# A change to a kernel

A Trainium2 kernel in raw Bass. Each change is traced through the code before it is run; then its result is given, and at the end why.

## The inputs

From the reference program:

~~~python
kernel_name = 'mk_seq_postln_d1_jaxref_r8_668b85'
~~~

The reference program's inputs, by name, type and shape:

~~~text
L0_attn_x: float32 [1, 2048, 128]
L0_attn_q_proj_weight: float32 [128, 128]
L0_attn_k_proj_weight: float32 [128, 128]
L0_attn_v_proj_weight: float32 [128, 128]
L0_attn_o_proj_weight: float32 [128, 128]
L0_ffn_ln1_w: float32 [128]
L0_ffn_ln1_b: float32 [128]
L0_ffn_w_qkv: float32 [128, 384]
L0_ffn_w_proj: float32 [128, 128]
L0_ffn_ln2_w: float32 [128]
L0_ffn_ln2_b: float32 [128]
L0_ffn_gate_w: float32 [128, 8]
L0_ffn_gate_b: float32 [8]
L0_ffn_w1: float32 [8, 128, 512]
L0_ffn_w2: float32 [8, 512, 128]
~~~

## The kernel

This version passes the check below. Parts that the changes do not touch are left out, as marked.

~~~python
from contextlib import ExitStack
import numpy as np
import concourse.bass as bass
from concourse import mybir
ALU = mybir.AluOpType
ACT = mybir.ActivationFunctionType
AX = mybir.AxisListType
F32 = mybir.dt.float32
BF16 = mybir.dt.bfloat16
F32R = mybir.dt.float32r
U32 = mybir.dt.uint32
I32 = mybir.dt.int32
S = 2048
D = 128
H = 16
DK = D // H
E = 8
HID = 4 * D
EPS = 1e-5
THETA = 10000.0
P = 128
NP = 2
ROWS = NP * NP * DK
BLK = 512
NB = S // BLK
TB = BLK // P
G = 4
HG = H // G
PAIRS = H // 2
SCALE = float(1.0 / np.sqrt(DK))
VW = DK + 1
NSUB = 32
LOWS = H * NSUB // P
LEAD = 4
KEPT = 3
OLD = (NB - 1) * TB
RDMA = 16 * HG
SHIFT = {1: 0.0, 2: 58.0}
OVER = 72.0
BELOW = 66.0
TS = 32
NT = 24
ROUNDS = NT * TS // P
SORTED = NT * TS
UP_AT = (25, 31, 38, 44, 50, 57)
TURN_AT = (29, 36, 42, 48, 54, 61)
DOWN_AT = (33, 40, 46, 53, 59, 63)
SORTED_AT = (22, 23)
TANH_AT = {at + 1: r for r, at in enumerate(UP_AT)}
SLOTS = 3
TURN_STEP = 3
PREP_AT = (
# ... lines 53 to 59 left out
def steps_of(causal, qb):
    return TB * (qb + 1) if causal else S // P
def run_list():
    found, t = [], 0
    for a in (1, 2):
        for qb in range(NB):
            T = steps_of(a == 1, qb)
            spans = [(g, 0, T) for g in range(G)]
            if a == 2 and qb == 0:
                spans = [(0, 0, OLD), (1, 0, OLD), (0, OLD, T), (1, OLD, T), (2, 0, T), (3, 0, T)]
            at = 0
# ... lines 71 to 75 left out
RUNS = run_list()
def runs_in(a, qb):
    return [r for r in RUNS if (r["a"], r["qb"]) == (a, qb)]
def first_step(a, qb):
    return runs_in(a, qb)[0]["t0"] if qb < NB else RUNS[-1]["t0"] + S // P if a == 2 else first_step(2, 0)
def side_order(up, turn, down):
    ops = [(at, name, r) for name, places in (("up", up), ("turn", turn), ("down", down)) for r, at in enumerate(places)]
    return [(SORTED_AT[n], "sorted", n) for n in range(2)] + sorted(ops)
IN_SHADE = side_order(UP_AT, TURN_AT, DOWN_AT)
AT_END = side_order(*(range(first, first + 6 * ROUNDS, 6) for first in (30, 38, 43)))
OPS = len(IN_SHADE)
def taken(b, name, r):
    if b < NB - 1:
        return b * OPS + 1 + [(n, q) for _, n, q in IN_SHADE].index((name, r))
    order = [(n, q) for _, n, q in AT_END]
    return b * OPS + sum(n != "up" for n, _ in order[:order.index((name, r)) + 1])
def issued(b, name, r):
    return b * OPS + 1 + [(n, q) for _, n, q in (IN_SHADE if b < NB - 1 else AT_END)].index((name, r))
def general_tiles(a, qb):
    banks = qb + 1 if a == 1 else NB
    return banks, sum(b + 1 if a == 1 else NB for b in range(qb))
def build(nc, xT_d, x_d, wa_d, wo_d, wqkv_d, wproj_d, ln1w_d, ln1b_d, ln2w_d, ln2b_d, gw_d, gb_d,
          w1_d, w2_d, cos_d, sin_d, ident_d, blk_d, cmask_d, iota_d, kc_d, out_d):
    ctx = ExitStack()
    with ctx:
        def sb(name, shape, dt=F32):
            return ctx.enter_context(nc.sbuf_tensor(name, shape, dt))
        def sem(name):
            return ctx.enter_context(nc.semaphore(name))
        KA = sb("key_rows", [P, G * S], F32R)
        QA = sb("query_rows", [P, 2 * G * BLK], F32R)
        QS = sb("query_rows_apart", [P, P], F32R)
# ... lines 108 to 113 left out
        V = sb("values", [P, (S // P) * H * VW])
        V2 = sb("values_2", [P, (S // P) * H * VW])
        Pr = sb("probs", [P, KEPT, HG, BLK])
        xn = sb("x_rows", [P, S // P, D])
        early = sb("early_late", [P, 3 * S])
        xT, cos, sin = (early[:, n * S:(n + 1) * S] for n in range(3))
        cmask = early[:, S:S + BLK + 3 * P]
        zsl = early[:, 0:SORTED].rearrange("p (r d) -> p r d", d=D)
        yS = zsl
        W2 = early[:, S:3 * S]
        wa = sb("w_attn1", [P, 5 * D])
        wo = sb("w_out1", [P, D])
        wqkv = sb("w_attn2", [P, 3 * D])
        wproj = sb("w_out2", [P, D])
        qa = sb("q_work", [P, BLK])
        qr = sb("q_rotated", [P, BLK])
        ka = sb("k_work", [P, BLK])
        kr = sb("k_rotated", [P, BLK])
        accs, attT = qr, kr
        half = sb("sums_so_far", [P, 2, BLK])
        gen_p, gen_pT, gen_att = half[:, 0, :], half[:, 1, :], kr
        sqk = sb("squares_blockdiag", [P, 3 * BLK + H * NSUB], BF16)
        sq = sqk[:, 0:3 * BLK].rearrange("p (n t) -> p n t", n=3)
        kblk = sqk[:, 3 * BLK:]
        tg = sqk[:, 0:4 * BLK].bitcast(F32).rearrange("p (n t) -> p n t", n=2)
        zb = sb("z_rows", [P, TB, D])
        att = sb("attn_rows", [P, TB, D])
        hT = sb("h_cols", [P, BLK])
        yb = wa[:, 0:TB * D].rearrange("p (i d) -> p i d", i=TB)
        xg = [early[:, 2 * BLK:3 * BLK], qa[:, :]]
        hTs2 = ka
        w1s = [stage[:, g, :] for g in range(4)]
        w2s = [stage[:, 4 + g, :] for g in range(3)] + [early[:, 3 * BLK:4 * BLK]]
        def w2_of(b, r):
            if b < NB - 1 or r % 2 == 0:
                return w2s
            return [V[:, g * HID:(g + 1) * HID] for g in range(4)]
        def w1_of(b, r):
            if b < NB - 1 or r == 3:
                return w1s
            if r == 2:
                return [V2[:, g * HID:(g + 1) * HID] for g in range(4)]
            return [Pr[:, r % 2, g, :] for g in range(4)]
        def sorted_cols(n):
            return hT[:, :] if n == 0 else early[:, SORTED:SORTED + SORTED - BLK]
        def slots(t):
            at = t * TS
            return sorted_cols(at // BLK)[:, at % BLK:at % BLK + TS]
# ... lines 162 to 164 left out
        before = sb("before", [P, P])
# ... lines 166 to 180 left out
        flags = sb("flags", [1, 4], I32)
        st = sb("ln_stats", [P, TB, 6])
        mv = sb("ln_meanvar", [P, TB, 2])
        nw = sb("ln_newton", [P, 7, TB])
# ... lines 185 to 199 left out
        ints = sb("slot_numbers", [P, 64], I32)
        dest, owner = ints[:, 0:TB], ints[0:1, 16:16 + NT]
        z_sorted = nc.dram_tensor("z_sorted", (SORTED, D), F32, kind="Internal").ap()
        y_sorted = nc.dram_tensor("y_sorted", (SORTED, D), F32, kind="Internal").ap()
        k_scratch = nc.dram_tensor("k_scratch", (2, NP, NP, DK, H, S), F32, kind="Internal").ap()
        q_scratch = nc.dram_tensor("q_scratch", (2, NP, NP, DK, H, S), F32, kind="Internal").ap()
        ps = ctx.enter_context(nc.psum_tensor("ps", [P, 8, BLK], F32))
        sums, ps7 = ps[:, 6, :], ps[:, 7, :]
        ps7r = ps7.rearrange("p (i d) -> p i d", i=TB)
        ld_a, ld_w, ld_x, ld_e, ld_c = (sem(n) for n in ("ld_a", "ld_w", "ld_x", "ld_e", "ld_cmask"))
        ld_b = [sem(f"ld_b{b}") for b in range(NB)]
        ld_m, ld_k, z_clear = sem("ld_m"), sem("ld_k"), sem("z_clear")
        init, zeros_set = sem("init"), sem("zeros_set")
        dch, pch = sem("dve_chain"), sem("pool_chain")
        S_set, exp, pv, evac_done, recip, pt, normed, cut_done = (
            sem(n) for n in ("scores", "exp", "values_mm", "sums_taken", "recip", "turned", "normed", "cut"))
        att_set, post_t, post_e, post_p, post_x = (sem(n) for n in ("att_set", "post_t", "post_e", "post_p", "post_x"))
        diag_set, bound_mm, bound_taken, ok_set, ok_mm, flag = (
            sem(n) for n in ("bound_diag_set", "bound_mm", "bound_taken", "ok_set", "ok_mm", "flag"))
        A = {}
        for a in (1, 2):
            s = {}
            for n in ("q_proj", "k_proj", "v_proj", "q_taken", "k_taken", "v_taken", "q_split", "k_split",
                      "sq_q", "sq_k", "nk_mm", "nk_max", "nq_mm", "nq_taken"):
                s[n] = sem(f"a{a}_{n}")
            for n in ("staged", "scored", "masked", "max", "exp", "turned", "copied", "summed", "unit", "att"):
                s["gen_" + n] = sem(f"a{a}_gen_{n}")
            A[a] = s
        k_out = [sem(f"k_out{b}") for b in range(NB)]
        q_out = [sem(f"q_out{b}") for b in range(NB)]
        k_rows = [sem(f"k_rows{b}") for b in range(NB)]
        k_early = [sem(f"k_rows_early{g}") for g in range(G)]
        k_late, mask_free, gen_passed = sem("k_rows_late"), sem("cmask_free"), sem("general_passed")
        q_rows = [sem(f"q_rows{n}") for n in range(2)]
        for n in ("k_sum", "q_sum", "q_cut"):
            A[1][n] = sem(f"a1_{n}")
        z, zT, hTs, kbd, low_mm, low_taken = (
            sem(n) for n in ("a2_z", "a2_zT", "a2_hT", "k_blockdiag_set", "low_mm", "low_taken"))
        m_z, m_zT, m_h, m_g, m_oh, m_rank, m_dest, m_owner = (
            sem(f"m_{n}") for n in ("z", "zT", "h", "g", "oh", "rank", "dest", "owner"))
        m_w1, m_w2, m_x = sem("m_w1_staged"), sem("m_w2_staged"), sem("m_x_taken")
        m_sent, m_sorted, m_side, m_taken, m_arg, m_tanh, m_hid, m_stored, m_back, m_out, m_done = (
            sem(f"m_{n}") for n in ("rows_sent", "rows_sorted", "side_mm", "side_taken", "tanh_arg", "tanh", "hid",
                                    "y_stored", "y_back", "out", "done"))
        def side_bank(b, k):
            return 7 if b < NB - 1 else 7 - k % 4
        def score_banks(t, p):
            at = 2 * ((2 * t + p) % SLOTS)
            return ps[:, at:at + 2, :]
        KAv = KA[:, :].rearrange("p (g t) -> p g t", g=G)
        QAv = QA[:, :].rearrange("p (s g t) -> p s g t", s=2, g=G)
        kaf, qaf = KAv.bitcast(F32), QAv.bitcast(F32)
        values_of = {1: V, 2: V2}
        Vv, V2v = (t[:, :].rearrange("p (k h w) -> p k h w", h=H, w=VW) for t in (V, V2))
        def rounded(p3, b):
            return p3[:, b, 0, :].bitcast(F32R)
        def run_step(r, n):
            causal, kt = r["a"] == 1, r["k0"] + n
            cut = causal and kt >= r["qb"] * TB
            done = sum(TB for q in RUNS[:r["n"]] if q["a"] == 1)
            return dict(r=r, t=r["t0"] + n, kt=kt, lo=(kt % TB) * P if cut else 0,
                        cut=2 * (done + kt % TB) + 1 if cut else None, start=n == 0, stop=kt == r["k1"] - 1)
        block = ctx.enter_context(nc.Block())
        @block.sync
        def _(sp):
# ... lines 265 to 273 left out
            def keys_out(a, b):
                sp.wait_ge(A[a]["k_split"], b + 1)
                for i in range(NP):
                    sp.dma_start(k_scratch[a - 1, i, :, :, :, b * BLK:(b + 1) * BLK].rearrange("j d h t -> (d h) j t"),
                                 k3[:, b]).then_inc(k_out[b], 16)
            def queries_out(a, b):
                sp.wait_ge(A[a]["q_split"], b + 1)
                for j in range(NP):
                    sp.dma_start(q_scratch[a - 1, :, j, :, :, b * BLK:(b + 1) * BLK].rearrange("i d h t -> (d h) i t"),
                                 q3[:, b]).then_inc(q_out[b], 16)
            def rows_in(rows, scratch, a, g0, g1, t0, t1, done):
                src = scratch[a - 1].rearrange("i j d (g f) t -> f (i j d) g t", f=HG)
                for f in range(HG):
                    sp.dma_start(rows[f * ROWS:(f + 1) * ROWS], src[f, :, g0:g1, t0:t1]).then_inc(done, 16)
            def first_key_rows(b):
                sp.wait_ge(k_out[b], 32)
                rows_in(kaf[:, :, b * BLK:(b + 1) * BLK], k_scratch, 1, 0, G, b * BLK, (b + 1) * BLK, k_rows[b])
            def query_rows(a, b):
                sp.wait_ge(q_out[b], 32 * a)
                rows_in(qaf[:, b % 2], q_scratch, a, 0, G, b * BLK, (b + 1) * BLK, q_rows[b % 2])
# ... lines 294 to 311 left out
            queries_out(1, 3)
            sp.dma_start(xn[:, :, :], x_d.rearrange("(t p) d -> p t d", p=P)).then_inc(ld_x, 16)
            sp.dma_start(cmask, cmask_d).then_inc(ld_c, 16)
            sp.wait_ge(zeros_set, 1)
            for n in range(ROUNDS // 2):
                sp.dma_start(z_sorted[2 * n * P:2 * (n + 1) * P, :].rearrange("(r p) d -> p r d", p=P),
                             half[:, 0, 0:2 * D].rearrange("p (r d) -> p r d", d=D)).then_inc(z_clear, 16)
            def scored(a, b):
                sp.wait_ge(S_set, 2 * first_step(a, b + 1))
                sp.wait_ge(gen_passed, (a - 1) * NB + b + 1)
            for qb in range(1, NB):
                scored(1, qb - 1)
# ... lines 324 to 329 left out
            for b in range(NB - 1):
                sp.wait_ge(k_out[b], 64)
            sp.wait_ge(gen_passed, NB)
            for g, r in enumerate(runs_in(1, NB - 1)):
                sp.wait_ge(S_set, 2 * (r["t0"] + S // P))
# ... lines 335 to 347 left out
            def sorted_rows(b):
                sp.wait_ge(m_sent, 16 * TB * (b + 1))
                sp.dma_start(zsl, z_sorted.rearrange("(r p) d -> p r d", p=P)).then_inc(m_sorted, 16)
            def rows_out(b):
                sp.wait_ge(m_out, b + 1)
                sp.dma_start(out_d[b * BLK:(b + 1) * BLK, :].rearrange("(i p) d -> p i d", p=P),
                             xn[:, b * TB:(b + 1) * TB, :]).then_inc(m_done, 16)
            for qb in range(1, NB + 1):
                if qb + 1 < NB:
# ... lines 357 to 364 left out
        def _(pe):
            def mm(out, l, r, start=True, stop=True):
                return nc.tensor.matmul(out, l, r, start=start, stop=stop, skip_group_check=True)
            def turned(out, rows, m=P):
                for i in range(TB):
                    last = nc.tensor.transpose(out[0:m, i * P:(i + 1) * P], rows(i), ident[:, :])
                return last
            def project1(b):
# ... lines 373 to 375 left out
                for n in (2, 3, 0, 1):
                    name = "q" if n < 2 else "k"
                    pe.wait_ge(s[name + "_taken"], b)
                    mm(ps[:, n, :], wa[:, n * D:(n + 1) * D], src).then_inc(s[name + "_proj"], 1)
                pe.wait_ge(s["v_taken"], b)
                for i in range(TB):
# ... lines 382 to 384 left out
            def turn_taken():
                if turns[0]:
                    pe.wait_ge(normed, turns[0])
            def project2_keys(b):
                s = A[2]
                turn_taken()
                pe.wait_ge(hTs, b + 1)
                mm(ps7, wqkv[:, D:2 * D], hT[:, :]).then_inc(s["k_proj"], 1)
            def project2_queries(b):
                s = A[2]
                turn_taken()
                pe.wait_ge(s["k_taken"], b + 1)
                mm(ps7, wqkv[:, 0:D], hT[:, :]).then_inc(s["q_proj"], 1)
            def project2_values(b):
                s = A[2]
                turn_taken()
                pe.wait_ge(s["q_taken"], b + 1)
                for i in range(TB):
                    last = mm(ps[:, 7, i * D:(i + 1) * D], hT[:, i * P:(i + 1) * P], wqkv[:, 2 * D:3 * D])
                last.then_inc(s["v_proj"], 1)
# ... lines 405 to 428 left out
            def lows(b, i):
                if b == i == 0:
                    pe.wait_ge(kbd, 1)
                pe.wait_ge(A[2]["nq_taken"], b + 1)
                turn_taken()
                pe.wait_ge(low_taken, b * LOWS + i)
                mm(ps7, sq[:, 2, i * P:(i + 1) * P], kblk[:, :]).then_inc(low_mm, 1)
            def bounds(a, *after):
                turn_taken()
                pe.wait_ge(*after)
                pe.wait_ge(diag_set, a)
                mm(ps[:, 7, 0:H], onesf[0:H, :], kdg[:, :]).then_inc(bound_mm, 1)
            def count_ok(a, *after):
                turn_taken()
                pe.wait_ge(*after)
                pe.wait_ge(ok_set, a)
                mm(ps[0:1, 7, 0:1], oks[:, 1:2], onesf[:, 0:1]).then_inc(ok_mm, 1)
            def keys_there(r):
                if r["a"] == 1:
                    pe.wait_ge(k_rows[r["qb"]], RDMA)
                elif r["qb"] == 0:
                    if r["opens"]:
                        pe.wait_ge(k_early[r["g"]], RDMA)
                    if r["closes"]:
                        pe.wait_ge(k_late, RDMA)
# ... lines 454 to 513 left out
            def turn(r, after):
                pe.wait_ge(evac_done, r["n"] + 1)
                turn_taken()
                if after is not None:
                    pe.wait_ge(*after)
                turned(ps7, lambda i: accs[:, i * P:(i + 1) * P]).then_inc(pt, 1)
                turns[0] = r["turn"] + 1
            def post_turn(n):
                pe.wait_ge(att_set, n + 1)
                turned(ps7, lambda i: att[:, i, :]).then_inc(post_t, 1)
            def post_project(n):
                pe.wait_ge(post_e, n + 1)
                for i in range(TB):
                    last = mm(ps[:, 7, i * D:(i + 1) * D], attT[:, i * P:(i + 1) * P], (wo if n < NB else wproj)[:, :])
                last.then_inc(post_p, 1)
            def z_turn(b):
                turn_taken()
                pe.wait_ge(z, b + 1)
                turned(ps7, lambda i: zb[:, i, :]).then_inc(zT, 1)
            def m_turn(b):
                pe.wait_ge(m_z, b + 1)
                turned(ps7, lambda i: zb[:, i, :]).then_inc(m_zT, 1)
            def m_gate(b):
                pe.wait_ge(m_h, b + 1)
                for i in range(TB):
                    last = mm(ps[:, 7, i * E:(i + 1) * E], hT[:, i * P:(i + 1) * P], gw[:, :])
                last.then_inc(m_g, 1)
            def m_ranks(b):
                pe.wait_ge(m_oh, b + 1)
                mm(ps[:, 7, 0:(TB + 1) * E], onesf[:, :], small[:, 0:(TB + 1) * E], True, False)
                mm(ps[:, 7, 0:TB * E], before[:, :], oh[:, :, :].rearrange("p i e -> p (i e)"), False, True).then_inc(m_rank, 1)
            def side_free(b, k, needs=None):
                turn_taken()
                if b < NB - 1:
                    pe.wait_ge(m_taken, b * OPS + k)
                    return
                for name, r in ([AT_END[k - 4][1:]] if k >= 4 else []) + ([needs] if needs else []):
                    if name == "up":
                        pe.wait_ge(m_x, r + 1)
                    else:
                        pe.wait_ge(m_taken, taken(b, name, r))
            def m_sorted_turn(b, k, n):
                pe.wait_ge(m_sorted, 16 * (b + 1))
                side_free(b, k)
                for r in range(4 * n, min(ROUNDS, 4 * n + 4)):
                    last = nc.tensor.transpose(ps[:, side_bank(b, k), r % 4 * P:(r % 4 + 1) * P], zsl[:, r, :], ident[:, :])
                last.then_inc(m_side, 1)
            def m_up(b, k, r, halves=(0, 1)):
                if 0 in halves:
                    pe.wait_ge(m_w1, 4 * (b * ROUNDS + r + 1))
                    side_free(b, k, ("sorted", 1))
                for n in halves:
                    c = slice(n * HID // 2, (n + 1) * HID // 2)
                    for g in range(4):
                        last = mm(ps[g * TS:(g + 1) * TS, side_bank(b, k), c], slots(4 * r + g), w1_of(b, r)[g][:, c])
                if 1 in halves:
                    last.then_inc(m_side, 1)
            def m_hid_turn(b, k, r):
                pe.wait_ge(m_hid, b * ROUNDS + r + 1)
                side_free(b, k)
                for c in range(TB):
                    last = nc.tensor.transpose(ps[:, side_bank(b, k), c * P:(c + 1) * P], xg[r % 2][:, c * P:(c + 1) * P], ident[:, :])
                last.then_inc(m_side, 1)
# ... lines 577 to 681 left out
        def _(act):
            def exps(step):
                r, t, lo = step["r"], step["t"], step["lo"]
                for p in range(2):
                    act.wait_ge(pv, 2 * (t + LEAD - KEPT) + p + 1)
                    act.wait_ge(S_set, 2 * t + p + 1)
                    nc.scalar.activation(Pr[:, t % KEPT, 2 * p:2 * p + 2, lo:BLK], score_banks(t, p)[:, :, lo:BLK],
                                         ACT.Exp, bias=-SHIFT[r["a"]], scale=SCALE).then_inc(exp, 1)
# ... lines 690 to 709 left out
            def attention(a, qb):
                for r in runs_in(a, qb):
                    for n in range(r["k1"] - r["k0"]):
                        exps(run_step(r, n))
                        if n == TURN_STEP and r["last"]:
                            general(a, qb)
                        if a == 2 and qb and r["at"] + n in TANH_AT:
                            tanh(qb - 1, TANH_AT[r["at"] + n])
            def tanh(b, r):
                act.wait_ge(m_arg, b * ROUNDS + r + 1)
                nc.scalar.activation(tg[:, r % 2, :], tg[:, r % 2, :], ACT.Tanh,
                                     scale=float(np.sqrt(2.0 / np.pi) * 0.044715)).then_inc(m_tanh, 1)
            def first_parts(b, name, work, p3, n):
                s = A[1]
                act.wait_ge(s[name + "_sum"], b + 1)
                if b:
                    act.wait_ge(s[f"n{name}_mm"], b)
                nc.scalar.activation(rounded(p3, b), work[:, :], ACT.Copy)
                nc.scalar.activation(sq[:, n, :], work[:, :], ACT.Square).then_inc(s["sq_k" if n else "q_cut"], 1)
# ... lines 729 to 740 left out
            def stage_up(r):
                for g in range(4):
                    e = act.value_load(owner[0:1, 4 * r + g:4 * r + g + 1], min_val=0, max_val=E - 1)
                    nc.scalar.activation(w1_of(b, r)[g], W1[:, bass.ds(e * HID, HID)], ACT.Copy).then_inc(m_w1, 1)
            act.wait_ge(m_owner, NB)
            for r in range(4):
                stage_up(r)
            for r in range(ROUNDS + 1):
# ... lines 749 to 755 left out
                if 1 <= r < ROUNDS - 3:
                    stage_up(r + 3)
        @block.gpsimd
        def _(pool):
            chain = [0]
            def link(ins):
                chain[0] += 1
                ins.then_inc(pch, 1)
                pool.wait_ge(pch, chain[0])
            def split1(b):
                s = A[1]
                pool.wait_ge(s["k_taken"], b + 1)
                nc.gpsimd.tensor_tensor(ka[:, :], ka[:, :], kr[:, :], ALU.add).then_inc(s["k_sum"], 1)
                pool.wait_ge(s["q_taken"], b + 1)
                nc.gpsimd.tensor_tensor(qa[:, :], qa[:, :], qr[:, :], ALU.add).then_inc(s["q_sum"], 1)
                pool.wait_ge(s["sq_k"], b + 1)
                nc.gpsimd.tensor_tensor(k3[:, b, 1, :], ka[:, :], k3[:, b, 0, :], ALU.subtract).then_inc(s["k_split"], 1)
                pool.wait_ge(s["q_cut"], b + 1)
                nc.gpsimd.tensor_tensor(q3[:, b, 1, :], qa[:, :], q3[:, b, 0, :], ALU.subtract).then_inc(s["q_split"], 1)
            def cut(step):
                i = step["lo"] // P
                for p in range(2):
                    pool.wait_ge(exp, 2 * step["t"] + p + 3)
                    at = Pr[:, step["t"] % KEPT, 2 * p:2 * p + 2, i * P:(i + 1) * P]
                    nc.gpsimd.affine_select(out=at, in_=at, compare_op=ALU.is_ge, fill=0.0, base=0,
                                            pattern=[[0, 2], [1, P]], channel_multiplier=-1).then_inc(cut_done, 1)
            def row_out(b, i):
                nc.gpsimd.indirect_dma_start(out=z_sorted, out_offset=bass.IndirectOffsetOnAxis(ap=dest[:, i:i + 1], axis=0),
                                             in_=zb[:, i, :], in_offset=None).then_inc(m_sent, 16)
            def pace(step):
                pool.wait_ge(exp, 2 * step)
            def experts(b):
                pool.wait_ge(m_dest, b + 1)
                if b == 0:
                    pool.wait_ge(z_clear, 16 * ROUNDS // 2)
                row_out(b, 0)
                if b == NB - 1:
                    for i in range(1, TB):
                        row_out(b, i)
                pool.wait_ge(m_owner, b + 1)
                if b == 0:
                    pool.wait_ge(ld_m, 16 * (1 + E))
                    for n in range(NB):
                        pool.wait_ge(k_out[n], 64)
                for r in range(ROUNDS):
                    mine = [pool.value_load(owner[0:1, t:t + 1], min_val=0, max_val=E - 1) for t in range(4 * r, 4 * r + 4)]
                    if b < NB - 1:
                        if r == 0:
                            row_out(b, 1)
                        else:
                            pool.wait_ge(m_side, issued(b, "up", r - 1))
                        for g, e in enumerate(mine):
                            nc.gpsimd.tensor_copy(w1s[g], W1[:, bass.ds(e * HID, HID)]).then_inc(m_w1, 1)
                        if r == 0:
                            row_out(b, 2)
                    ago = 1 if b < NB - 1 else 2
                    if r >= ago:
                        pool.wait_ge(m_side, issued(b, "down", r - ago))
                    for g, e in enumerate(mine):
                        nc.gpsimd.tensor_copy(w2_of(b, r)[g], W2[:, bass.ds(e * HID, HID)]).then_inc(m_w2, 1)
                    if r == 0 and b < NB - 1:
                        row_out(b, 3)
                for r0, r1 in ((0, 4), (4, ROUNDS)):
                    pool.wait_ge(m_taken, taken(b, "down", r1 - 1))
                    nc.gpsimd.dma_start(y_sorted[r0 * P:r1 * P, :].rearrange("(r p) d -> p r d", p=P), yS[:, r0:r1, :]
                                        ).then_inc(m_stored, 16)
                pool.wait_ge(m_stored, 32 * (b + 1))
                for i in range(TB):
                    if b < NB - 2:
                        pace(first_step(2, b + 2) + 1 + i)
                    nc.gpsimd.indirect_dma_start(out=zb[:, i, :], out_offset=None, in_=y_sorted,
                                                 in_offset=bass.IndirectOffsetOnAxis(ap=dest[:, i:i + 1], axis=0)).then_inc(m_back, 16)
            link(nc.gpsimd.memset(V[:, :], 1.0))
            link(nc.gpsimd.memset(oks[:, :], 0.0))
            pool.sem_inc(init, 1)
            pool.sem_inc(pv, 2 * LEAD)
            pool.sem_inc(exp, 2)
            for b in range(NB):
                split1(b)
            link(nc.gpsimd.memset(V2[:, :], 1.0))
            pool.sem_inc(init, 1)
            for b in range(NB):
                pool.wait_ge(A[1]["v_taken"], b + 1)
            for qb in range(NB):
                for r in runs_in(1, qb):
                    for i in range(TB):
                        cut(run_step(r, qb * TB + i))
            for b in range(NB):
                experts(b)
        @block.vector
        def _(dve):
            chain = [0]
            def link(ins):
                chain[0] += 1
                ins.then_inc(dch, 1)
                dve.wait_ge(dch, chain[0])
            tt, ts, copy = nc.vector.tensor_tensor, nc.vector.tensor_scalar, nc.vector.tensor_copy
            def mark(ins, s, n):
                ins.then_inc(s, 1)
                dve.wait_ge(s, n)
            def rsqrt(y, v, h, t, turns):
                link(ts(y.bitcast(I32), v.bitcast(I32), -0.5, 1597463007.0, ALU.mult, ALU.add))
                link(ts(h, v, -0.5, None, ALU.mult))
                for _ in range(turns):
                    link(tt(t, y, y, ALU.mult))
                    link(tt(t, t, h, ALU.mult))
                    link(nc.vector.scalar_tensor_tensor(out=y, in0=t, scalar=1.5, in1=y, op0=ALU.add, op1=ALU.mult))
            def layernorm(dst, src):
                for i in range(TB):
                    ins = nc.vector.bn_stats(st[:, i, :], src[:, i, :])
                link(ins)
                for i in range(TB):
                    ins = nc.vector.bn_aggr(mv[:, i, :], st[:, i, :])
                link(ins)
                v, y, h, t = (nw[:, n, :] for n in range(4))
                link(ts(v, mv[:, :, 1], EPS, None, ALU.add))
                rsqrt(y, v, h, t, 3)
                for i in range(TB):
                    ins = ts(dst[:, i, :], src[:, i, :], mv[:, i, 0:1], nw[:, 1, i:i + 1], ALU.subtract, ALU.mult)
                return ins
            def rotate1(b):
                s = A[1]
                c = slice(b * BLK, (b + 1) * BLK)
                dve.wait_ge(ld_b[b], 48)
                dve.wait_ge(s["k_proj"], 2 * b + 2)
                dve.wait_ge(s["k_split"], b)
                tt(ka[:, :], ps[:, 2, :], cos[:, c], ALU.mult)
                tt(kr[:, :], ps[:, 3, :], sin[:, c], ALU.mult).then_inc(s["k_taken"], 1)
                dve.wait_ge(s["q_proj"], 2 * b + 2)
                dve.wait_ge(s["q_split"], b)
                tt(qa[:, :], ps[:, 0, :], cos[:, c], ALU.mult)
                tt(qr[:, :], ps[:, 1, :], sin[:, c], ALU.mult).then_inc(s["q_taken"], 1)
            def norms1(b):
                s = A[1]
                dve.wait_ge(s["q_cut"], b + 1)
                dve.wait_ge(s["sq_k"], b + 1)
                tt(sq[:, 2, :], q3[:, b, 0, :], k3[:, b, 0, :], ALU.mult).then_inc(s["sq_q"], 1)
                take_key_norms(1, b)
                take_query_norms(1, b)
            def take_key_norms(a, b):
                s = A[a]
                dve.wait_ge(s["nk_mm"], b + 1)
                mark(nc.vector.tensor_reduce(kmx[:, (b > 0):(b > 0) + 1], ps[0:H, 7, :], AX.X, ALU.max),
                     s["nk_max"], b + 1)
                if b:
                    link(tt(kmx[:, 0:1], kmx[:, 0:1], kmx[:, 1:2], ALU.max))
            def take_query_norms(a, b):
                s = A[a]
                dve.wait_ge(s["nq_mm"], b + 1)
                if a == 1:
                    copy(low[:, b * TB:(b + 1) * TB, :], ps[:, 5, 0:TB * H].rearrange("p (i h) -> p i h", i=TB))
                mark(nc.vector.tensor_reduce(qmx[:, (b > 0):(b > 0) + 1], ps[0:H, 6 if a == 1 else 7, :], AX.X, ALU.max),
                     s["nq_taken"], b + 1)
                if b:
                    link(tt(qmx[:, 0:1], qmx[:, 0:1], qmx[:, 1:2], ALU.max))
            def bound(a):
                u, y, h, t = (bw[:, m:m + 1] for m in range(4))
                link(ts(u, qmx[:, 0:1], kmx[:, 0:1], 1e-20, ALU.mult, ALU.add))
                rsqrt(y, u, h, t, 2)
                link(tt(u, u, y, ALU.mult))
                ts(kdg[:, :], ident[0:H, 0:H], u, 1.03, ALU.mult, ALU.mult).then_inc(diag_set, 1)
                dve.wait_ge(bound_mm, a)
                mark(ts(small_u[:, :], ps[:, 7, 0:H], (SHIFT[a] + OVER) / SCALE, None, ALU.is_le), bound_taken, a)
            def check(a):
                link(nc.vector.tensor_reduce(oks[:, 2:3], small_u[:, :], AX.X, ALU.min))
                link(ts(wide, small, (SHIFT[a] - BELOW) / SCALE, None, ALU.is_ge))
                link(nc.vector.tensor_reduce(oks[:, 0:1], wide, AX.X, ALU.min))
                link(tt(oks[:, 0:1], oks[:, 0:1], oks[:, 2:3], ALU.mult))
                ts(oks[:, 1:2], oks[:, 0:1], -1.0, 1.0, ALU.mult, ALU.add).then_inc(ok_set, 1)
            def take_ok(a):
                dve.wait_ge(ok_mm, a)
                mark(copy(flags[0:1, a - 1:a], ps[0:1, 7, 0:1]), flag, a)
            bad = {}
            def general(a, qb):
# ... lines 930 to 935 left out
                with dve.If(bad[a] != 0):
# ... lines 937 to 941 left out
                    with dve.Fori(0, G) as g:
                        with dve.Fori(0, TB) as i:
                            with dve.Fori(0, HG) as hh:
                                unit = g * (TB * HG) + i * HG + hh
                                chained = unit * each + qb * units * each
                                ts(QS[:, :], QA[:, bass.ds(g * BLK + i * P + qb % 2 * G * BLK, P)].bitcast(F32),
                                   of_head[:, bass.ds(hh, 1)], None, ALU.mult).then_inc(s["gen_staged"], 1)
                                dve.wait_ge(s["gen_scored"], unit + (qb * units + 1))
                                if a == 1:
                                    tt(ps[:, banks - 1, :], ps[:, banks - 1, :], cmask[:, bass.ds(i * -P + 3 * P, BLK)], ALU.add
                                       ).then_inc(s["gen_masked"], 1)
                                    dve.wait_ge(s["gen_masked"], chained + 1)
                                nc.vector.tensor_reduce(gen_max[:, :], ps[:, 0:banks, :], AX.XY, ALU.max).then_inc(s["gen_masked"], 1)
                                dve.wait_ge(s["gen_masked"], chained + (each - 1))
                                ts(gen_max[:, :], gen_max[:, :], -SCALE, None, ALU.mult).then_inc(s["gen_max"], 1)
                                for c in range(banks):
                                    dve.wait_ge(s["gen_turned"], unit * banks + (older * units + c + 1))
                                    copy(gen_pT, ps[:, c, :]).then_inc(s["gen_copied"], 1)
                                dve.wait_ge(s["gen_summed"], unit + (qb * units + 1))
                                nc.vector.reciprocal(gen_rec[:, :], ps[:, 4, DK:VW]).then_inc(s["gen_masked"], 1)
                                dve.wait_ge(s["gen_masked"], chained + each)
                                ts(gen_att[:, bass.ds(i * D + g * (HG * DK) + hh * DK, DK)], ps[:, 4, 0:DK], gen_rec[:, 0:1], None,
                                   ALU.mult).then_inc(s["gen_unit"], 1)
                    dve.wait_ge(s["gen_unit"], (qb + 1) * units)
                dve.sem_inc(gen_passed, 1)
            def settled(a, qb):
                n = (a - 1) * NB + qb
                dve.wait_ge(normed, (n + 1) * G)
                with dve.If(bad[a] != 0):
                    mark(copy(att.rearrange("p i d -> p (i d)"), gen_att[:, :]), A[a]["gen_att"], qb + 1)
                dve.sem_inc(att_set, 1)
            def evac(r):
                dve.wait_ge(pv, 2 * (LEAD + r["t0"] + r["k1"] - r["k0"]))
                if r["opens"] and r["closes"]:
                    ins = copy(accs[:, :], sums)
                elif r["closes"]:
                    ins = tt(accs[:, :], sums, half[:, r["g"], :], ALU.add)
                else:
                    ins = copy(half[:, r["g"], :], sums)
                ins.then_inc(evac_done, 1)
            def norm(n):
                g = n % G
                dve.wait_ge(pt, n + 1)
                v = ps7.rearrange("q (p i h c) -> q p i h c", p=2, i=TB, h=2)
                mark(nc.vector.reciprocal(rec[:, :, :, :], v[:, :, :, :, DK]), recip, n + 1)
                for p in range(2):
                    o = att[:, :, (g * HG + 2 * p) * DK:(g * HG + 2 * p + 2) * DK].rearrange("q i (h d) -> q i h d", h=2)
                    ins = tt(o, v[:, p, :, :, 0:DK], rec[:, p].unsqueeze(3).to_broadcast([P, TB, 2, DK]), ALU.mult)
                ins.then_inc(normed, 1)
            def post(n):
                qb = n % NB
                dve.wait_ge(post_t, n + 1)
                copy(attT[:, :], ps7).then_inc(post_e, 1)
                dve.wait_ge(post_p, n + 1)
                xb = xn[:, qb * TB:(qb + 1) * TB, :]
                if n == 0:
                    dve.wait_ge(ld_x, 16)
                mark(tt(xb if n < NB else yb[:, :, :], xb, ps7r, ALU.add), post_x, n + 1)
            def rows_to_h(b, due):
                xb = xn[:, b * TB:(b + 1) * TB, :]
                link(layernorm(xb, xb))
                due(11)
                y, v, h, t = (nw[:, n, :] for n in (1, 4, 5, 6))
                link(tt(v, y, y, ALU.mult))
                link(tt(v, v, mv[:, :, 1], ALU.mult))
                link(ts(v, v, EPS, None, ALU.add))
                rsqrt(y, v, h, t, 3)
                for i in range(TB):
                    ins = ts(zb[:, i, :], xb[:, i, :], y[:, i:i + 1], None, ALU.mult)
                ins.then_inc(z, 1)
            def split2(b, due):
# ... lines 1013 to 1015 left out
                dve.wait_ge(zT, b + 1)
                ts(hT[:, :], ps7, ln[:, 0:1], ln[:, 1:2], ALU.mult, ALU.add).then_inc(hTs, 1)
                due(at[1])
                dve.wait_ge(s["k_proj"], b + 1)
# ... lines 1020 to 1049 left out
                for i, p in enumerate(at[6]):
                    due(p)
                    dve.wait_ge(low_mm, b * LOWS + i + 1)
                    mark(nc.vector.tensor_reduce(low[:, b * TB + i, :], ps7.rearrange("p (h t) -> p h t", t=NSUB), AX.X, ALU.max),
                         low_taken, b * LOWS + i + 1)
            def route(b):
                xb = xn[:, b * TB:(b + 1) * TB, :]
                layernorm(zb, yb).then_inc(m_z, 1)
                dve.wait_ge(m_zT, b + 1)
                ts(hT[:, :], ps7, ln[:, 2:3], ln[:, 3:4], ALU.mult, ALU.add).then_inc(m_h, 1)
                link(tt(xb, xb, yb[:, :, :], ALU.add))
                dve.wait_ge(m_g, b + 1)
                link(tt(lg[:, :, :], ps[:, 7, 0:TB * E].rearrange("p (i e) -> p i e", i=TB),
                        gb[:, :].unsqueeze(1).to_broadcast([P, TB, E]), ALU.add))
                for i in range(TB):
                    ins = nc.vector.max(mx8[:, i, :], lg[:, i, :])
                link(ins)
                for i in range(TB):
                    ins = nc.vector.max_index(ix8[:, i, :], mx8[:, i, :], lg[:, i, :])
                link(ins)
                link(copy(ixf[:, :], ix8[:, :, 0]))
                for i in range(TB):
                    ins = ts(oh[:, i, :], iota[:, :], ixf[:, i:i + 1], None, ALU.is_equal)
                link(ins)
                if b == 0:
                    dve.wait_ge(ld_k, 16)
                    link(nc.vector.memset(cum[:, 0, :], 0.0))
                for i in range(TB):
                    ins = tt(cum[:, i + 1, :], cum[:, i, :], oh[:, i, :], ALU.add)
                    if i < TB - 1:
                        link(ins)
                ins.then_inc(m_oh, 1)
                dve.wait_ge(m_rank, b + 1)
                count = ps[:, 7, TB * E:(TB + 1) * E]
                marks = wide[:, 0:E * BLK // TS].rearrange("p (e k) -> p e k", e=E)
                link(tt(marks, count.unsqueeze(2).to_broadcast([P, E, BLK // TS]),
                        fills.unsqueeze(1).to_broadcast([P, E, BLK // TS]), ALU.is_gt))
                link(nc.vector.tensor_reduce(ntile, marks, AX.X, ALU.add))
                sums_of = wide[:, 0:2 * E * E].rearrange("p (a e) -> p a e", e=E)
                link(tt(sums_of, ntile.unsqueeze(1).to_broadcast([P, 2 * E, E]), tri, ALU.mult))
                link(nc.vector.tensor_reduce(ends, sums_of, AX.X, ALU.add))
                link(tt(place, ps[:, 7, 0:TB * E].rearrange("p (i e) -> p i e", e=E),
                        ends[:, 0:E].unsqueeze(1).to_broadcast([P, TB, E]), ALU.add))
                link(tt(place, place, oh[:, :, :], ALU.mult))
                link(nc.vector.tensor_reduce(destf, place, AX.X, ALU.add))
                mark(copy(dest, destf), m_dest, b + 1)
                passed = wide[:, 0:NT * E].rearrange("p (t e) -> p t e", e=E)
                link(tt(passed, ends[:, E:2 * E].unsqueeze(1).to_broadcast([P, NT, E]),
                        numbers.unsqueeze(2).to_broadcast([P, NT, E]), ALU.is_le))
                link(nc.vector.tensor_reduce(tilef, passed, AX.X, ALU.add))
                mark(ts(owner, tilef[0:1, :], float(E - 1), None, ALU.min), m_owner, b + 1)
            def gelu_arg(b, r):
                x, t = xg[r % 2], tg[:, r % 2, :]
                if b < NB - 1:
                    link(tt(t, x, x, ALU.mult))
                nc.vector.scalar_tensor_tensor(out=t, in0=t, scalar=1.0 / 0.044715, in1=x, op0=ALU.add, op1=ALU.mult
                                               ).then_inc(m_arg, 1)
            def gelu(b, r):
                dve.wait_ge(m_tanh, b * ROUNDS + r + 1)
                x, t = xg[r % 2], tg[:, r % 2, :]
                nc.vector.scalar_tensor_tensor(out=x, in0=t, scalar=1.0, in1=x, op0=ALU.add, op1=ALU.mult
                                               ).then_inc(m_hid, 1)
            def experts(b, order, due):
                for k, (at, name, r) in enumerate(order):
                    if name == "turn":
                        due(at - 1)
                        gelu(b, r)
                    due(at)
                    if name == "up" and b == NB - 1:
                        dve.wait_ge(m_x, r + 1)
                        gelu_arg(b, r)
                        continue
                    n = taken(b, name, r)
                    dve.wait_ge(m_side, issued(b, name, r))
                    side = ps[:, side_bank(b, k), :]
                    if name == "sorted":
                        c = sorted_cols(r)
                        mark(ts(c, side[:, 0:c.shape[1]], ln[:, 2:3], ln[:, 3:4], ALU.mult, ALU.add), m_taken, n)
                    elif name == "up":
                        mark(copy(xg[r % 2], side), m_taken, n)
                        gelu_arg(b, r)
                    elif name == "turn":
                        mark(copy(hTs2[:, :], side), m_taken, n)
                    else:
                        mark(ts(yS[:, r, :], side[:, 0:D], 0.5, None, ALU.mult), m_taken, n)
            def add_experts(b):
                xb = xn[:, b * TB:(b + 1) * TB, :]
                dve.wait_ge(m_back, 16 * TB * (b + 1))
                link(tt(xb, xb, zb[:, :, :], ALU.add))
            def finish(b):
                xb = xn[:, b * TB:(b + 1) * TB, :]
                layernorm(xb, xb).then_inc(m_out, 1)
            def attention(a, qb):
                events = []
                for r in runs_in(a, qb):
                    end = r["at"] + r["k1"] - r["k0"]
                    events.append((end + 1, lambda r=r: evac(r)))
                    if r["closes"] and not r["last"]:
                        events.append((end + TURN_STEP, lambda r=r: norm(r["turn"])))
                    if r["last"]:
                        events.append((r["at"] + TURN_STEP, lambda: general(a, qb)))
                events.sort(key=lambda e: e[0])
                def due(step):
                    while events and events[0][0] <= step:
                        events.pop(0)[1]()
                n = (a - 1) * NB + qb
                if n:
# ... lines 1157 to 1161 left out
                    check(1)
                    due(OK1_AT)
                    take_ok(1)
                elif a == 1 or qb == 0:
                    if n == NB:
                        dve.wait_ge(z_clear, 16 * ROUNDS // 2)
                        link(ts(before[:, :], cmask[:, 3 * P:4 * P], 0.0, None, ALU.is_lt))
                        dve.sem_inc(mask_free, 1)
                    due(10)
                    rows_to_h(n - 1, due)
                    split2(n - 1, due)
                    if n == NB:
                        due(BOUND2_AT)
                        bound(2)
                        check(2)
                        due(OK2_AT)
                        take_ok(2)
                else:
                    if qb >= 2:
                        add_experts(qb - 2)
                    route(qb - 1)
                    due(17)
                    if qb >= 2:
                        finish(qb - 2)
                    due(19)
                    experts(qb - 1, IN_SHADE, due)
                due(S)
            nc.vector.memset(half[:, 0, 0:2 * D], 0.0).then_inc(zeros_set, 1)
            nc.vector.memset(sums, 0.0)
            link(nc.vector.memset(onesf[:, :], 1.0))
            dve.wait_ge(ld_w, 32)
            copy(blk[:, :], blkf[:, :]).then_inc(init, 1)
            rotate1(0)
            norms1(0)
            rotate1(1)
            for b in range(1, NB):
                if b + 1 < NB:
                    rotate1(b + 1)
                norms1(b)
            dve.wait_ge(ld_e, 16 * 10)
            dve.wait_ge(init, 3)
            for a in (1, 2):
                for qb in range(NB):
                    attention(a, qb)
            norm(2 * NB * G - 1)
            settled(2, NB - 1)
            post(2 * NB - 1)
            at_once = lambda step: None
            b = NB - 1
            add_experts(b - 1)
            route(b)
            finish(b - 1)
            experts(b, AT_END, at_once)
            add_experts(b)
            finish(b)
def kernel(**inputs):
    import concourse.bacc as _bacc
    from concourse.bass_utils import run_bass_kernel_spmd as _run
    def by_column(w, swapped=False):
        w = np.asarray(w).reshape(D, H, DK // 2, 2)
        return (w[:, :, :, ::-1] if swapped else w).reshape(D, H, DK).transpose(0, 2, 1).reshape(D, D)
    x = inputs["L0_attn_x"].reshape(S, D)
    wq = np.asarray(inputs["L0_attn_q_proj_weight"]).T
    wk = np.asarray(inputs["L0_attn_k_proj_weight"]).T
    wv = np.asarray(inputs["L0_attn_v_proj_weight"]).T
    wqkv = np.asarray(inputs["L0_ffn_w_qkv"])
    inv = (1.0 / THETA ** (np.arange(0, DK, 2, dtype=np.float32) / np.float32(DK))).astype(np.float32)
    ang = np.arange(S, dtype=np.float32)[None, :] * inv[:, None]
    c, s = np.cos(ang).astype(np.float32), np.sin(ang).astype(np.float32)
    cos = np.repeat(np.repeat(c, 2, axis=0), H, axis=0)
    sin = np.repeat(np.stack([-s, s], axis=1).reshape(DK, S), H, axis=0)
    p = np.arange(P)
    given = dict(
        xT=np.asarray(x).T, x=x,
        wa=np.concatenate([by_column(wq), by_column(wq, True), by_column(wk), by_column(wk, True), wv], axis=1),
        wo=np.asarray(inputs["L0_attn_o_proj_weight"]).T,
        wqkv=np.concatenate([by_column(wqkv[:, 0:D]), by_column(wqkv[:, D:2 * D]), wqkv[:, 2 * D:]], axis=1),
        wproj=inputs["L0_ffn_w_proj"],
        ln1w=inputs["L0_ffn_ln1_w"].reshape(D, 1), ln1b=inputs["L0_ffn_ln1_b"].reshape(D, 1),
        ln2w=inputs["L0_ffn_ln2_w"].reshape(D, 1), ln2b=inputs["L0_ffn_ln2_b"].reshape(D, 1),
        gw=inputs["L0_ffn_gate_w"], gb=np.tile(np.asarray(inputs["L0_ffn_gate_b"]).reshape(1, E), (P, 1)),
        w1=inputs["L0_ffn_w1"], w2=inputs["L0_ffn_w2"],
        cos=cos, sin=sin, ident=np.eye(P, dtype=np.float32),
        blk=(p[:, None] % H == np.arange(H)[None, :]).astype(np.float32),
        cmask=np.where(np.arange(-3 * P, BLK)[None, :] > p[:, None], -3e38, 0.0).astype(np.float32),
        iota=np.tile(np.arange(E, dtype=np.float32), (P, 1)),
        kc=np.concatenate([np.tile(np.concatenate([
            TS * np.tril(np.ones((E, E)), -1).ravel(), np.tril(np.ones((E, E))).ravel(),
            TS * np.arange(BLK // TS), np.arange(NT), np.zeros(2 * P - 2 * E * E - BLK // TS - NT - HG)]).astype(np.float32), (P, 1)),
            (p[:, None] // ROWS == np.arange(HG)[None, :]).astype(np.float32)], axis=1),
    )
    nc = _bacc.Bacc("TRN2", target_bir_lowering=False, num_devices=1, dynamic_dma_scratch_size=2048)
    arrays, args = {}, []
    for name, a in given.items():
        a = np.ascontiguousarray(a)
        arrays[f"in_{name}"] = a
        args.append(nc.dram_tensor(f"in_{name}", a.shape, mybir.dt.from_np(a.dtype), kind="ExternalInput").ap())
    out = nc.dram_tensor("out_0", (S, D), F32, kind="ExternalOutput").ap()
    build(nc, *args, out)
    r = _run(nc, [arrays], core_ids=[0])
    return r.results[0]["out_0"].reshape(1, S, D)
~~~

## The check

Each version is built for the chip and then run in the instruction-level simulator with its race detector on. The run must end, and the outputs must be finite and agree with the reference within bounds. A version can fail by a data race, a semaphore race, a deadlock, NaN or inf, wrong values, a read of memory that it has not written, or a refusal by the build. The simulator fills memory that was never written with NaN and refuses most reads of bytes that still belong to an earlier tile. The race detector takes semaphore waits and drains, with what follows from them, as order. Queue order serves between TensorE's matmuls and transposes, except in the row-tile case below; on another engine it does not order a compute instruction's write after an earlier compute instruction's read, whatever the distance. It also counts as data races, when nothing orders them, two engines on one PSUM bank and 32-partition quadrant, reads included; two matmuls from different row tiles of one tiling mode into one bank and quadrant; and two Pool instructions in which different Q7 cores both read or both write the same 16 partitions, the cores being counted from each operand's start partition. A wait on an engine's compute instruction covers its earlier compute instructions. Most reads of SBUF or PSUM bytes last written under another tensor's name are refused, padding included.

## Change 1, to the kernel above

~~~diff
--- before.py
+++ after.py
@@ -132,6 +132,7 @@
         accs, attT = qr, kr
         half = sb("sums_so_far", [P, 2, BLK])
         gen_p, gen_pT, gen_att = half[:, 0, :], half[:, 1, :], kr
+        yback = half[:, 0, :].rearrange("p (i d) -> p i d", i=TB)
         sqk = sb("squares_blockdiag", [P, 3 * BLK + H * NSUB], BF16)
         sq = sqk[:, 0:3 * BLK].rearrange("p (n t) -> p n t", n=3)
         kblk = sqk[:, 3 * BLK:]
@@ -237,6 +238,7 @@
             sem(n) for n in ("a2_z", "a2_zT", "a2_hT", "k_blockdiag_set", "low_mm", "low_taken"))
         m_z, m_zT, m_h, m_g, m_oh, m_rank, m_dest, m_owner = (
             sem(f"m_{n}") for n in ("z", "zT", "h", "g", "oh", "rank", "dest", "owner"))
+        m_tile = [sem(f"m_y_back_tile{i}") for i in range(TB)]
         m_w1, m_w2, m_x = sem("m_w1_staged"), sem("m_w2_staged"), sem("m_x_taken")
         m_sent, m_sorted, m_side, m_taken, m_arg, m_tanh, m_hid, m_stored, m_back, m_out, m_done = (
             sem(f"m_{n}") for n in ("rows_sent", "rows_sorted", "side_mm", "side_taken", "tanh_arg", "tanh", "hid",
@@ -806,25 +808,24 @@
                             pool.wait_ge(m_side, issued(b, "up", r - 1))
                         for g, e in enumerate(mine):
                             nc.gpsimd.tensor_copy(w1s[g], W1[:, bass.ds(e * HID, HID)]).then_inc(m_w1, 1)
-                        if r == 0:
-                            row_out(b, 2)
+                            if r == 0 and g % 2:
+                                row_out(b, 2 + g // 2)
                     ago = 1 if b < NB - 1 else 2
                     if r >= ago:
                         pool.wait_ge(m_side, issued(b, "down", r - ago))
                     for g, e in enumerate(mine):
                         nc.gpsimd.tensor_copy(w2_of(b, r)[g], W2[:, bass.ds(e * HID, HID)]).then_inc(m_w2, 1)
-                    if r == 0 and b < NB - 1:
-                        row_out(b, 3)
                 for r0, r1 in ((0, 4), (4, ROUNDS)):
                     pool.wait_ge(m_taken, taken(b, "down", r1 - 1))
                     nc.gpsimd.dma_start(y_sorted[r0 * P:r1 * P, :].rearrange("(r p) d -> p r d", p=P), yS[:, r0:r1, :]
                                         ).then_inc(m_stored, 16)
                 pool.wait_ge(m_stored, 32 * (b + 1))
+                pool.wait_ge(gen_passed, NB + min(b + 2, NB))
                 for i in range(TB):
                     if b < NB - 2:
                         pace(first_step(2, b + 2) + 1 + i)
-                    nc.gpsimd.indirect_dma_start(out=zb[:, i, :], out_offset=None, in_=y_sorted,
-                                                 in_offset=bass.IndirectOffsetOnAxis(ap=dest[:, i:i + 1], axis=0)).then_inc(m_back, 16)
+                    nc.gpsimd.indirect_dma_start(out=yback[:, i, :], out_offset=None, in_=y_sorted,
+                                                 in_offset=bass.IndirectOffsetOnAxis(ap=dest[:, i:i + 1], axis=0)).then_inc(m_back if b < NB - 1 else m_tile[i], 16)
             link(nc.gpsimd.memset(V[:, :], 1.0))
             link(nc.gpsimd.memset(oks[:, :], 0.0))
             pool.sem_inc(init, 1)
@@ -864,6 +865,8 @@
                 for i in range(TB):
                     ins = nc.vector.bn_stats(st[:, i, :], src[:, i, :])
                 link(ins)
+                return normalize(dst, src)
+            def normalize(dst, src):
                 for i in range(TB):
                     ins = nc.vector.bn_aggr(mv[:, i, :], st[:, i, :])
                 link(ins)
@@ -1092,6 +1095,8 @@
                         ends[:, 0:E].unsqueeze(1).to_broadcast([P, TB, E]), ALU.add))
                 link(tt(place, place, oh[:, :, :], ALU.mult))
                 link(nc.vector.tensor_reduce(destf, place, AX.X, ALU.add))
+                if b:
+                    dve.wait_ge(m_back, 16 * TB * b)
                 mark(copy(dest, destf), m_dest, b + 1)
                 passed = wide[:, 0:NT * E].rearrange("p (t e) -> p t e", e=E)
                 link(tt(passed, ends[:, E:2 * E].unsqueeze(1).to_broadcast([P, NT, E]),
@@ -1135,7 +1140,7 @@
             def add_experts(b):
                 xb = xn[:, b * TB:(b + 1) * TB, :]
                 dve.wait_ge(m_back, 16 * TB * (b + 1))
-                link(tt(xb, xb, zb[:, :, :], ALU.add))
+                link(tt(xb, xb, yback, ALU.add))
             def finish(b):
                 xb = xn[:, b * TB:(b + 1) * TB, :]
                 layernorm(xb, xb).then_inc(m_out, 1)
@@ -1177,11 +1182,10 @@
                         due(OK2_AT)
                         take_ok(2)
                 else:
-                    if qb >= 2:
-                        add_experts(qb - 2)
                     route(qb - 1)
                     due(17)
                     if qb >= 2:
+                        add_experts(qb - 2)
                         finish(qb - 2)
                     due(19)
                     experts(qb - 1, IN_SHADE, due)
@@ -1208,12 +1212,18 @@
             post(2 * NB - 1)
             at_once = lambda step: None
             b = NB - 1
+            route(b)
             add_experts(b - 1)
-            route(b)
             finish(b - 1)
             experts(b, AT_END, at_once)
-            add_experts(b)
-            finish(b)
+            for i in range(TB):
+                row = xn[:, b * TB + i, :]
+                dve.wait_ge(m_tile[i], 16)
+                link(tt(row, row, yback[:, i, :], ALU.add))
+                last = nc.vector.bn_stats(st[:, i, :], row)
+            link(last)
+            xb = xn[:, b * TB:(b + 1) * TB, :]
+            normalize(xb, xb).then_inc(m_out, 1)
 def kernel(**inputs):
     import concourse.bacc as _bacc
     from concourse.bass_utils import run_bass_kernel_spmd as _run
~~~

### Trace

1. The diff, in order.
- `yback` is a new view of `half[:, 0, :]`, [128, 4, 128] fp32.
- `m_tile` adds four semaphores.
- Pool: `row_out(b, 2)` and `row_out(b, 3)` move in between the first w1 copies.
- Pool: a new wait on `gen_passed`. Gathers go to `yback`, not `zb`; the last block's gathers raise `m_tile[i]`.
- DVE: `layernorm` is split, its second part becoming `normalize`.
- `route` waits on `m_back` before `dest` is rewritten.
- `add_experts` reads `yback` and runs after `route` and `due(17)`.
- Tail: `route(3)` comes before `add_experts(2)`. The last block is added and measured tile by tile, then normalised.

2. View and operands. 4 × 128 = 512 columns fills `half[:, 0, :]` exactly. `tt(xb, xb, yback)` has [128, 4, 128] on every side, all in SBUF from partition 0. The tail's `row` and `yback[:, i, :]` are both [128, 128], and `bn_stats` fills `st[:, i, :]` of 6. Space does not grow. The printed semaphores come to roughly 135, so four more stay under the 256 on the core, of which some are reserved.

3. Scatter calls. For b < 3, r = 0: g = 1 gives `row_out(b, 2)` and g = 3 gives `row_out(b, 3)`. With tiles 0 and 1 that makes four, so `m_sent` rises by 64 and `sorted_rows` meets `16 * TB * (b + 1)`. For b = 3 all four still go out. The scatters depend on no w1 or w2 copy, so their position blocks nothing.

4. Who else owns `half[:, 0, :]`? The zero fill is read by the `z_clear` DMAs, and Pool waits `z_clear` at 48 in `experts(0)`. `evac` writes and reads it only for split runs, all in attention(2, 0). Those DVE instructions precede `experts(0)` on DVE, whose `mark`s raise `m_taken`; Pool waits `taken(0, "down", 5)` before the gathers. The last user is `general`, through `gen_p`.

5. Can `general` meet a gather or an unread result? Gather 0 waits `gen_passed` ≥ 4 + 2 = 6, reached after general(2, 1). The next one, general(2, 2), sits at the last run's `at + TURN_STEP`, 48 + 3 = 51. In attention(2, 2) `add_experts(0)` runs before `due(19)`, so the values have been read. Gather 1 waits 7, after general(2, 2), and is read in attention(2, 3) before step 51. Gather 2 waits 8; no general follows. Gather 3 also waits 8. The hidden part of `general` is not judged, but its printed end waits `gen_unit` before `dve.sem_inc(gen_passed, 1)`. That `sem_inc` is a sequencer update, which the Trainium skill's PSUM page says is no completion signal by itself; here it stands behind the `gen_unit` wait. On the ordinary path, the split-run `evac` order from step 4 rests on `m_taken`, so nothing leans on it.

6. Can the new Pool wait hang? DVE passes general(2, 1) at step 51, while `experts(0)` handles down ops up to step 63. Pool reaches `gen_passed` only after `taken(0, "down", 5)` and both stores, so the value is already there. For b = 2, the same holds with 8. For b = 3 it is long past.

7. Next gather over the previous read. Gather 1 follows `m_taken` from `experts(1)`, which DVE does after `add_experts(0)`, a linked instruction. Gather 2 follows `add_experts(1)` likewise. In the tail `add_experts(2)` precedes `experts(3, AT_END)`, and gather 3 waits for its down results. Each write after read is closed by a completion wait.

8. `zb` lost its gather, and with it the early `m_back` wait. What orders `layernorm(zb, yb)` of route(1) after the scatters that read `zb`? SP waits `m_sent` ≥ 64, loads `zsl`, raises `m_sorted`; PE waits it in `m_sorted_turn` and raises `m_side`; DVE waits `m_side` in `experts(0)`. The chain covers all four scatters in full, not by queue order. PE's read in `m_turn` is closed by `m_zT`. The same chain serves b = 2 and 3.

9. `dest` is read by the indirect gathers. For b = 1, `dve.wait_ge(m_back, 64)` stands before `copy(dest, destf)`; b = 2 waits 128; b = 3 waits 192. `m_back` receives 64 from each of blocks 0 to 2, so 192 is reached and block 3 adds nothing. Each wait needs the full count of all DMAs in flight, so a partial DMA count cannot satisfy it. `owner` is written after this wait, hence after Pool's loads of the earlier block.

10. Everything in `route` before that wait now may overlap gathers of b - 1. It writes `zb`, `hT`, `xb` of block b, `lg`, `oh`, `cum`, `wide` and the small tables. The gathers touch `y_sorted`, `dest` and `yback`. `hT` was last read by PE's gate and up matmuls, which the down `m_side` waits cover; `cum` and `oh` are covered by `m_rank`. `place` and `destf` are DVE scratch, and the gathers read only `dest`. No shared byte remains.

11. `y_sorted`: stores of block b must follow gathers of b - 1. Pool waits `taken(b, "down", 3)`, which DVE raises after route(b)'s `m_back` wait. Closed. `yS` shares bytes with `zsl`; the next load needs `m_sent` from scatters that Pool issues after `m_stored`.

12. Could DVE's wait inside `route` deadlock with the pacing? Gather 0, tile 3 needs `exp` ≥ 2 × (first_step(2, 2) + 4). `exp` starts at 2, so ACT need only finish step first + 2. The old code held DVE on these same gathers before anything in `route`; now DVE serves `m_z`, `m_h` and `m_oh` first, which only frees PE earlier. The PE placement lines are left out, but the DVE wait now sits later in its stream with the same producers. No cycle forms. For b = 2 there is no pace.

13. Moved add. In attention(2, 2), route(1) touches `xn` block 1, `add_experts(0)` block 0. `finish(0)` reuses `st`, `mv`, `nw`; route's linked operations after its layernorm have completed those reads. `m_out` still rises in order 1, 2, 3, 4, and each `rows_out` reads its own block.

14. `normalize` is defined before any call executes, returns its last `ts`, and `layernorm` passes it on, so `.then_inc` works. In the tail, tile i waits `m_tile[i]` ≥ 16, fed by one DMA, so 16 means landed. The add is linked before `bn_stats`; `link(last)` completes all four statistics before `bn_aggr`. `mv` and `nw` were last read in `finish(2)`, with many DVE waits in `experts(3)` since. Each tile gets the same sum and statistics as before.

15. Weighing. No fault is met. The riskiest access is the gather into `half[:, 0, :]`, shared with the split-run sums and the general path; the `m_taken` wait and `pool.wait_ge(gen_passed, NB + min(b + 2, NB))` close it. Next comes the early write of `zb`, closed by the `m_sent`, `m_sorted`, `m_side` chain. The forecast is that the version passes, with the hidden PE schedule as the remaining doubt.

Verdict before the run: it passes the check (chance of passing: 90 in 100).

### Result

The version passed the check.

## Why change 1 passed

A near version failed with a semaphore race:

~~~text
SemaphoreRace: DVE (I-18734) waits for semaphore $232 m_y_back >= 208, which can be met by Pool (I-16066) (incremented it to 208) and also by Pool (I-16075) (incremented it to 256): on hardware the wait may pass after either.
~~~

From that version to this one:

~~~diff
--- before.py
+++ after.py
@@ -239,4 +239,5 @@
         m_z, m_zT, m_h, m_g, m_oh, m_rank, m_dest, m_owner = (
             sem(f"m_{n}") for n in ("z", "zT", "h", "g", "oh", "rank", "dest", "owner"))
+        m_tile = [sem(f"m_y_back_tile{i}") for i in range(TB)]
         m_w1, m_w2, m_x = sem("m_w1_staged"), sem("m_w2_staged"), sem("m_x_taken")
         m_sent, m_sorted, m_side, m_taken, m_arg, m_tanh, m_hid, m_stored, m_back, m_out, m_done = (
@@ -825,5 +826,5 @@
                         pace(first_step(2, b + 2) + 1 + i)
                     nc.gpsimd.indirect_dma_start(out=yback[:, i, :], out_offset=None, in_=y_sorted,
-                                                 in_offset=bass.IndirectOffsetOnAxis(ap=dest[:, i:i + 1], axis=0)).then_inc(m_back, 16)
+                                                 in_offset=bass.IndirectOffsetOnAxis(ap=dest[:, i:i + 1], axis=0)).then_inc(m_back if b < NB - 1 else m_tile[i], 16)
             link(nc.gpsimd.memset(V[:, :], 1.0))
             link(nc.gpsimd.memset(oks[:, :], 0.0))
@@ -1218,5 +1219,5 @@
             for i in range(TB):
                 row = xn[:, b * TB + i, :]
-                dve.wait_ge(m_back, 16 * (TB * b + i + 1))
+                dve.wait_ge(m_tile[i], 16)
                 link(tt(row, row, yback[:, i, :], ALU.add))
                 last = nc.vector.bn_stats(st[:, i, :], row)
~~~

The place most easily broken is the tail, where each tile of the last block is added while later gathers may still be in flight. `dve.wait_ge(m_tile[i], 16)`, fed only by `.then_inc(m_back if b < NB - 1 else m_tile[i], 16)`, keeps it right: one gather per semaphore, so 16 means that tile has landed.

The near version raised `m_back` for all four last gathers and waited `16 * (TB * b + i + 1)`. With b = 3 and i = 0 that is 208, the printed wait. The four gathers take the count to 208, 224, 240 and 256, and the message names the first and last of these as Pool increments that can meet the wait.

The message states the rule: different increments may meet one wait. The DMA page of the Trainium skill gives the mechanism. A DMA's 16 increments come from engines that finish independently, so a later gather's early completions can fill an earlier one's count. On a chip, stale `yback` rows could then be added (not run).

Whole-block waits on `m_back` stay sound. 64, 128 and 192 are the full totals of all gathers issued by then, since Pool starts block b's gathers only after `m_dest`, which DVE raises after waiting `16 * TB * b`.

The trace in hindsight. The forecast was right. Step 14 decided it: `m_tile[i]` ≥ 16 is "fed by one DMA, so 16 means landed". Step 9 gave the same reasoning for the full-count waits 64, 128 and 192.

Step 1 is false in "move in between the first w1 copies" as to tile 3: `g % 2` puts `row_out(b, 2)` after the second copy and `row_out(b, 3)` after the fourth and last. Step 3's g = 1 and g = 3 are right, and nothing depends on it.

Step 15 ranked the gather into `half[:, 0, :]` as riskiest; the near run failed at the tail's shared count. Steps 5 and 12 rested partly on left-out lines of `general` and the PE schedule. The result settles step 12's hang doubt for this run; the general path's ordering on a chip remains not run.

To carry over. When a whole-batch DMA wait is split into per-tile waits, check whether several DMAs in flight raise the same semaphore: a wait below their combined total proves no particular tile landed, while one semaphore per tile does.
